# A change to a kernel

A Trainium2 kernel in raw Bass. Each change is traced through the code before it is run; then its result is given, and at the end why.

## The inputs

The reference program's inputs, by name, type and shape:

~~~text
L0_attn_x: float32 [16, 512, 128]
L0_attn_Wq: float32 [128, 128]
L0_attn_Wk: float32 [128, 32]
L0_attn_Wv: float32 [128, 32]
L0_attn_Wo: float32 [128, 128]
L0_ffn_Win: float32 [128, 64]
L0_ffn_bin_: float32 [64]
L0_ffn_W1: float32 [64, 16]
L0_ffn_b1: float32 [64, 16]
L0_ffn_W2: float32 [64, 16]
L0_ffn_b2: float32 [64]
L0_ffn_Wout: float32 [64, 128]
L0_ffn_bout: float32 [128]
L1_attn_W_toP: float32 [128, 64]
L1_attn_W_U: float32 [128, 64, 4]
L1_attn_W_F: float32 [128, 64]
L1_attn_W_V: float32 [64, 4]
L1_attn_W_lam: float32 [64, 64]
L1_attn_B_mat: float32 [64, 64]
L1_attn_C_mat: float32 [64, 64]
L1_attn_W_fromP: float32 [64, 128]
L1_ffn_gate_w: float32 [8, 128]
L1_ffn_w1: float32 [8, 128, 512]
L1_ffn_w2: float32 [8, 512, 128]
~~~

## The kernel

This version passes the check below. Parts that the changes do not touch are left out, as marked.

~~~python
from contextlib import ExitStack
import concourse.bass as bass
from concourse import mybir
F32 = mybir.dt.float32
BF16 = mybir.dt.bfloat16
U32 = mybir.dt.uint32
F32R = mybir.dt.float32r
ALU = mybir.AluOpType
ACT = mybir.ActivationFunctionType
AX = mybir.AxisListType
P = 128
NB = 16
T = 512
D = 128
C = T // P
EPS = 1e-5
NH, NKV = 16, 4
HD = D // NH
GH = NH // NKV
SCALE = HD ** -0.5
PARTS = 3
KEPT = [PARTS - j for j in range(PARTS)]
KFIRST = [sum(KEPT[:j]) for j in range(PARTS)]
KQ = sum(KEPT) * HD
KM = KQ + 2
HALF = P // 2
MASKED = -1.0e38
M = 64
# ... lines 29 to 31 left out
E = 8
F = 512
FC = F // P
K = 2 * T // E
PR = 64
W = 2
TURNS = NB // W
# ... lines 39 to 42 left out
class Constants:
    def __init__(self, nc, w, sb, sem):
        self.nc, self.w, self.h = nc, w, {}
        h = self.h
        for n, s, d in [
            ("nb1p", [P, HT], F32), ("w2d", [P, HT, M], F32), ("woutz", [P, W, D], F32), ("gbias", [P, len(HV)], F32),
            ("yrow", [P, D], F32), ("cosk", [W * NKV * HD, T], F32), ("sink", [W * NKV * HD, T], F32),
            ("selb", [P, 2 * P], BF16), ("maskb", [P, P], BF16),
            ("wtf", [P, P], F32), ("wlam", [P, PR], F32), ("bmat", [PR, PR], F32), ("wcw", [P, D], F32),
            ("b1w2", [P, HT], F32), ("csum", [P, len(HV)], F32), ("wv4", [P, M * 4], F32), ("ct", [PR, PR], F32),
        ]:
            h[n] = sb(n, s, d)
        packs = []
        for name, columns in (("pack", PACK), ("pack_late", PACK_LATE)):
            pack, first = sb(name, [P, sum(c for _, c in columns)], F32), 0
            for n, c in columns:
                h[n] = pack[:, first:first + c]
                first += c
            packs.append((pack[:], w[name]))
        self.of_ffn = [packs[0], (h["yrow"][:], w["bout"].to_broadcast([P, D]))]
        self.of_rope = [packs[1], (h["cosk"][:], w["cosk"]), (h["sink"][:], w["sink"])]
        self.of_scan = [(h["wv4"][:], w["wv4"].to_broadcast([P, M * 4])), (h["wtf"][:, M:P], w["wf"]), (h["wlam"][PR:P, :], w["wlam"]),
# ... lines 65 to 71 stand in the diff
            sp.dma_start(xres[:, i * W:(i + 1) * W, :].rearrange("p n (c d) -> p n c d", c=C),
                         self.w["x"][i * W:(i + 1) * W].rearrange("n (c p) d -> p n c d", p=P)).then_inc(x_in[i], 16)
        load_x(0)
        for dst, src in self.of_ffn:
            sp.dma_start(dst, src).then_inc(self.ffn_in, 16)
# ... lines 77 to 83 left out
    def arrived(self, eng):
        eng.wait_ge(self.ffn_in, 16 * len(self.of_ffn))
    def prepare(self, dve, bank):
        v, h = self.nc.vector, self.h
        b1w2, csum = h["b1w2"], h["csum"]
        self.arrived(dve)
# ... lines 90 to 92 left out
        for x, made in enumerate(HV.values()):
            part = v.tensor_reduce(csum[:, x:x + 1], b1w2[:, 0:made], AX.X, ALU.add)
# ... lines 95 to 101 left out
        for b in range(W):
            half = slice(b * M, (b + 1) * M)
            v.tensor_copy(h["woutz"][half, b, :], h["wout2"][half, :])
        v.tensor_scalar(h["yrow"][:], h["yrow"][:], 0.5, None, ALU.mult)
        dve.wait_ge(self.gbias_full, 1)
        v.tensor_scalar(h["gbias"][:], bank[:, 0:len(HV)], 0.5, None, ALU.mult).then_inc(self.prepared, 1)
        dve.wait_ge(self.prepared, 1)
    def fold_bias(self, pe, bank):
        pe.wait_ge(self.biased, 1)
        pe.matmul(bank[:, 0:len(HV)], self.h["pairsum"][:], self.h["csum"][:], start=True, stop=True).then_inc(self.gbias_full, 1)
# ... lines 112 to 118 stand in the diff
        v.tensor_reduce(h["wtf"][:, 0:M], h["wu"][:].rearrange("p (m a) -> p m a", a=4), AX.X, ALU.add).then_inc(self.wt_done, 1)
        dve.wait_ge(self.wt_done, 1)
        v.tensor_tensor(h["wtf"][:, 0:M], h["wtf"][:, 0:M], h["wtop"][:], ALU.add)
        dve.wait_ge(self.wc_full, 1)
        v.tensor_copy(h["wcw"][PR:P, :], bank[PR:P, 0:D]).then_inc(self.scan_done, 1)
        dve.wait_ge(self.scan_done, 1)
    def fold_out(self, pe, bank):
        pe.wait_ge(self.scan_in, 16 * len(self.of_scan))
        pe.matmul(bank[PR:P, 0:D], self.h["ct"][:], self.h["wcw"][0:PR, :], start=True, stop=True).then_inc(self.wc_full, 1)
class Norm:
    def __init__(self, nc, name, sb, sem, h, xres):
        self.nc, self.h, self.xres = nc, h, xres
        self.stats = sb(name + "_stats", [P, W * C, 6], F32)
        self.mv = sb(name + "_mv", [P, W * C, 2], F32)
        self.vare = sb(name + "_vare", [P, W * C], F32)
        self.less = sb(name + "_less", [P, W * C], F32)
        self.rstd = sb(name + "_rstd", [P, W * C], F32)
        self.shift = sb(name + "_shift", [P, W * C], F32)
        self.xhat = [sb(f"{name}_xhat{b}", [P, T], F32) for b in range(W)]
        self.stats_done, self.mv_done = sem(name + "_stats_done"), sem(name + "_mv_done")
        self.var_done, self.rstd_done, self.shift_done = sem(name + "_var_done"), sem(name + "_rstd_done"), sem(name + "_shift_done")
        self.xhat_done = sem(name + "_xhat_done")
        self.dve_turn, self.pool_turn = sem(name + "_dve_turn"), sem(name + "_pool_turn")
# ... lines 142 to 192 left out
class Gate:
    def __init__(self, nc, sb, sem, h, probs, bank):
        self.nc, self.h, self.probs, self.bank = nc, h, probs, bank
        self.each = probs[:].rearrange("p c (n e) -> p (c n) e", e=E)
        self.mx = sb("mx", [P, C * NB], F32)
        self.den = sb("den", [P, C * NB], F32)
        self.rden = sb("rden", [P, C * NB], F32)
        self.scored, self.read, self.maxed, self.lessened = sem("scored"), sem("scores_read"), sem("maxed"), sem("lessened")
        self.exp_done, self.summed, self.inverted = sem("exp_done"), sem("summed"), sem("inverted")
        self.probs_done = sem("probs_done")
    def tensor(self, pe, i, b, xhat_t):
        if b == 0:
            after(pe, self.read, i)
        for c in range(C):
            at = (b * C + c) * E
            mm = pe.matmul(self.bank[:, at:at + E], xhat_t[:, c * P:(c + 1) * P], self.h["gw"][:], start=True, stop=True)
        mm.then_inc(self.scored, 1)
    def keep(self, dve, i):
        dve.wait_ge(self.scored, (i + 1) * W)
        self.nc.vector.tensor_copy(self.probs[:, :, bass.ds(i * W * E, W * E)].rearrange("p c (b e) -> p b c e", b=W),
                                   self.bank[:, 0:W * C * E].rearrange("p (b c e) -> p b c e", b=W, c=C)).then_inc(self.read, 1)
# ... lines 214 to 216 left out
    def softmax(self, dve):
        v = self.nc.vector
        dve.wait_ge(self.read, TURNS)
        v.tensor_reduce(self.mx[:], self.each, AX.X, ALU.max).then_inc(self.maxed, 1)
# ... lines 221 to 223 left out
        v.tensor_reduce(self.den[:], self.each, AX.X, ALU.add).then_inc(self.summed, 1)
# ... lines 225 to 233 left out
def after(eng, sem, value):
    if not (isinstance(value, int) and value <= 0):
        eng.wait_ge(sem, value)
# ... lines 237 to 244 left out
        turn(r + 4, r + 3, r + 2, r + 1)
    turn(None, TURNS - 1, TURNS - 2, TURNS - 3)
    turn(None, None, TURNS - 1, TURNS - 2)
    turn(None, None, None, TURNS - 1)
def unrolled(turn):
# ... lines 250 to 256 stand in the diff
    gbias = h["gbias"][:, at:at + 1]
    with ExitStack() as tmp:
        t = lambda n, s, d: tmp.enter_context(nc.sbuf_tensor(f"{name}_{n}", s, d))
        s = lambda n: sem(f"{name}_{n}")
        bank = lambda n: tmp.enter_context(nc.psum_tensor(f"{name}_{n}_ps", [P, T], F32))
        if qkv:
            norm1 = Norm(nc, "n1", t, s, h, xres)
        norm2 = Norm(nc, "n2", t, s, h, xres)
        xhat_t = [t(f"xhat_t{b}", [P, T], F32) for b in range(W)]
        xhat2_t = [t(f"xhat2_t{b}", [P, T], F32) for b in range(W)]
# ... lines 267 to 273 stand in the diff
        xt2_ps = s_ps if qkv else y_ps
        x_loaded = s("x_loaded")
        xt_full, xt_read, s_full, s_read, hid_done, hid_a_done, hid_used = (
            s("xt_full"), s("xt_read"), s("s_full"), s("s_read"), s("hid_done"), s("hid_a_done"), s("hid_used"))
        g_read, bias_added, y_full, x_added, xt2_full, xt2_read = (
            s("g_read"), s("bias_added"), s("y_full"), s("x_added"), s("xt2_full"), s("xt2_read"))
        bias_turn = s("bias_turn")
        if qkv:
            KR = NKV * HD
            TILES = [(f"q{b}", P) for b in range(W)] + [("k", W * KR)]
            NT = len(TILES)
            OUT = [16] * W + [16 * W * PARTS]
            rot = {}
            for n, rows in TILES:
                rot[n] = dict(a=t(f"{n}a", [rows, T], F32), b=t(f"{n}b", [rows, T], F32),
                              parts=t(f"{n}parts", [rows, PARTS, T], BF16))
# ... lines 290 to 298 left out
        with nc.Block() as block:
            @block.sync
            def _(sp):
                if qkv:
                    constants.load(sp, xres, x_in)
                    for i in range(TURNS):
                        sp.wait_ge(x_in[i], 16)
                        sp.sem_inc(x_loaded, 1)
                def parts(i):
# ... lines 308 to 312 left out
                    for b in range(W):
                        rows = loads.k_dram[i * W + b].rearrange("(x p) t -> p x t", p=KR)
# ... lines 315 to 323 left out
                if qkv:
                    due = [(u, g) for u in range(2) for g in range(NKV)]
                    for i in range(TURNS):
                        parts(i)
                        if i == 1:
                            for u in range(2):
                                sp.wait_ge(loads.keys_set, u + 1)
# ... lines 331 to 345 left out
            def _(pe):
                def channels(i):
                    for j in range(HT):
                        for b in range(W):
# ... lines 350 to 353 left out
                            mm = pe.matmul(g_ps[b * M:(b + 1) * M, :], h["w2d"][:, j, :], hid[b][j][:],
                                           start=(j == 0), stop=(j == HT - 1))
                            if b == W - 1:
                                mm.then_inc(hid_used, 1)
                def output(i, tail):
                    pe.wait_ge(g_read, i + 1)
                    for b in range(W):
                        if qkv and tail is not None:
                            after(pe, rope_read, tail * 2 * NT)
                        for c in range(C):
                            mm = pe.matmul(y_ps[b][:, c * P:(c + 1) * P], g_t[:, c * P:(c + 1) * P], h["woutz"][:, b, :],
                                           start=True, stop=True)
                        mm.then_inc(y_full, 1)
# ... lines 367 to 374 left out
                def keys(i):
                    for j, wt in enumerate(("wk", "wks")):
                        pe.wait_ge(rope_read, i * 2 * NT + j + 1)
                        for b in range(W):
                            mm = pe.matmul(r_ps[j][b * KR:(b + 1) * KR, :], h[wt][:], xhat2_t[b][:], start=True, stop=True)
                        mm.then_inc(rope_full, 1)
                def values(i):
                    pe.wait_ge(rope_read, i * 2 * NT + 3)
                    for b in range(W):
                        for c in range(C):
                            mm = pe.matmul(r_ps[2][:, (b * C + c) * KR:(b * C + c + 1) * KR], xhat2_t[b][:, c * P:(c + 1) * P], h["wv"][:],
                                           start=True, stop=True)
                    mm.then_inc(v_full, 1)
# ... lines 388 to 391 left out
                def turn_first(head):
                    for b in range(W):
                        pe.wait_ge(norm1.xhat_done, head * W + b + 1)
                        transpose_chunks(pe, xt_ps[b], norm1.xhat[b], h["ident"]).then_inc(xt_full, 1)
                def project_in(head):
                    for b in range(W):
                        pe.wait_ge(xt_read, head * W + b + 1)
                        pe.matmul(s_ps[b][:], h["win2"][:], xhat_t[b][:], start=True, stop=True).then_inc(s_full, 1)
# ... lines 400 to 403 left out
                def turn_qkv(ahead, head, middle, tail):
                    if is_first(middle):
                        pe.wait_ge(constants.prepared, 1)
# ... lines 407 to 425 left out
                def turn_gate(ahead, head, middle, tail):
# ... lines 427 to 440 left out
                if qkv:
                    constants.arrived(pe)
                    constants.fold_bias(pe, r_ps[1])
                pipeline(pe, turn_qkv if qkv else turn_gate)
# ... lines 445 to 450 stand in the diff
            def _(act):
                a = nc.scalar
                def split(tail, steps):
                    for x in steps:
# ... lines 455 to 462 left out
                def turn(ahead, head, middle, tail):
                    if qkv and is_first(middle):
                        act.wait_ge(constants.prepared, 1)
# ... lines 466 to 472 left out
                    if head is not None:
                        for b in range(W):
                            act.wait_ge(xt_full, head * W + b + 1)
                            a.activation(xhat_t[b][:], xt_ps[b][:], ACT.Copy).then_inc(xt_read, 1)
                    if qkv and tail is not None and not is_first(tail):
                        split(tail - 1, LATE)
                    if head is not None:
                        for b in range(W):
                            act.wait_ge(s_full, head * W + b + 1)
                            a.activation(s_in[b][:], s_ps[b][:], ACT.Identity, bias=h["bin2"][:]).then_inc(s_read, 1)
                        for b in range(W):
                            act.wait_ge(s_read, head * W + b + 1)
# ... lines 485 to 511 left out
            def _(pool):
# ... lines 513 to 532 left out
                def turn(ahead, head, middle, tail):
                    if head is not None:
                        if qkv and is_first(head):
                            pool.wait_ge(constants.prepared, 1)
# ... lines 537 to 559 left out
            def _(dve):
                v = nc.vector
                def hidden(i, *parts):
                    for j in range(made):
                        for b in parts:
                            dve.wait_ge(s_read, i * W + b + 1)
# ... lines 566 to 568 left out
                def rope(i, x):
                    n, rows = TILES[x]
                    after(dve, parts_out[x], i * OUT[x])
                    for j, (dst, tab) in enumerate((("a", "cos"), ("b", "sin"))):
                        dve.wait_ge(rope_full, (i * NT + x) * 2 + j + 1)
                        v.tensor_tensor(rot[n][dst][:], r_ps[(2 * x + j) % 4][0:rows, :], h[tab + n[0]][:], ALU.mult).then_inc(rope_read, 1)
                def turn(ahead, head, middle, tail):
                    if ahead is not None and (qkv or not is_first(ahead)):
                        if qkv and isinstance(ahead, int):
                            dve.wait_ge(x_in[ahead], 16)
                        elif qkv:
                            dve.wait_ge(x_loaded, ahead + 1)
# ... lines 581 to 583 left out
                    if qkv and is_first(tail):
                        dve.wait_ge(constants.rope_in, 16 * len(constants.of_rope))
                    if middle is not None:
                        dve.wait_ge(bias_added, middle + 1)
                        for b in range(W):
                            dve.wait_ge(y_full, middle * W + b + 1)
                            v.tensor_tensor(xres[:, middle * W + b, :], y_ps[b][:], xres[:, middle * W + b, :], ALU.add).then_inc(x_added, 1)
# ... lines 591 to 599 left out
                    if qkv and tail is not None:
                        dve.wait_ge(v_full, tail + 1)
                        v.tensor_copy(v_all[:, bass.ds(tail * W, W), :],
                                      r_ps[2][:, 0:W * C * KR].rearrange("p (b x) -> p b x", b=W)).then_inc(v_read, 1)
                    if not qkv and tail is not None and not is_first(tail):
                        gate.keep(dve, tail - 1)
                    if not qkv and ahead is not None and not is_first(ahead):
                        norm1.apply_dve(dve, ahead, xt_full)
# ... lines 608 to 613 stand in the diff
class Loads:
    def __init__(self, sb, sem, q_dram, k_dram):
        self.q_dram, self.k_dram = q_dram, k_dram
        self.qr = [sb(f"qr{u}", [P, NH // 2 * T], BF16) for u in range(2)]
        self.kr = [sb(f"kr{u}", [P, NKV * T], BF16) for u in range(2)]
        self.arrived = [[sem(f"qk_in{u}{g}") for g in range(NKV)] for u in range(2)]
        self.keys_set = sem("keys_set")
    def clear(self, eng):
        for u in range(2):
            eng.memset(self.kr[u][:], 1.0).then_inc(self.keys_set, 1)
    def load(self, sp, n, u, g):
        q = self.q_dram[n].rearrange("(r g a s) t -> s g r a t", g=NKV, a=2, s=2)
        k = self.k_dram[n].rearrange("(r h) t -> r h t", h=NKV)
        for half in range(2):
            for j, kept in enumerate(KEPT):
                at = half * HALF + KFIRST[j] * HD
                sp.dma_start(self.qr[u][at:at + kept * HD, g * 2 * T:(g + 1) * 2 * T].rearrange("r (a t) -> r a t", a=2),
                             q[half, g, 0:kept * HD]).then_inc(self.arrived[u][g], 16)
            sp.dma_start(self.kr[u][half * HALF:half * HALF + KQ, g * T:(g + 1) * T], k[:, g, :]).then_inc(self.arrived[u][g], 16)
LA = 3
X_TILES = [[(0, j, 0)] for j in range(GH)] + [[(1, j, 0), (3, j, 384)] for j in range(GH)] + \
          [[(2, i, 0), (2, i + 2, 256)] for i in range(GH // 2)]
NX = len(X_TILES)
S_TILES = [(3, (0, 1)), (3, (2, 3)), (2, (0, 1)), (2, (2, 3)), (1, (0, 1, 2, 3)), (0, (0, 1, 2, 3))]
NS = len(S_TILES)
S_AFTER = {0: 0, 2: 1, 3: 2, 5: 3, 6: 4, 8: 5}
NG = NKV // 2
# ... lines 641 to 647 stand in the diff
        ps = lambda n, s, d: tmp.enter_context(nc.psum_tensor(f"at_{n}_ps", s, d))
        s = lambda n: sem(f"at_{n}")
# ... lines 650 to 669 stand in the diff
        pool_turn = s("pool_turn")
        def schedule(eng, first, step, flush):
            first()
            step(0, 0, 0)
            with eng.Fori(0, NB // 2 - 2) as i:
# ... lines 675 to 685 left out
        FIRST, LAST = (0, 0, 0), (NB - 1, 1, NB // 2 - 1)
        def use(n, g, rows):
            if is_first(n):
                return LA - 1 + g + (0 if rows else 1)
# ... lines 690 to 692 left out
        with nc.Block() as block:
            @block.sync
            def _(sp):
                def maxima(n, u, r, g):
                    sp.wait_ge(m2_done, n * NKV + g + 1)
                    sp.dma_start(m_dram[u].rearrange("a r q -> r a q")[g * GH * C:(g + 1) * GH * C], m_parts[g % 2][:]).then_inc(m_stored, 16)
                    sp.wait_ge(m_stored, (n * NKV + g + 1) * 16)
                    for half in range(2):
                        sp.dma_start(qr[u][half * HALF + KQ:half * HALF + KM, g * 2 * T:(g + 1) * 2 * T].rearrange("a (x t) -> a x t", x=2),
                                     m_dram[u].rearrange("a (g x s c) q -> s g a x (c q)", g=NKV, x=2, s=2)[half, g]).then_inc(m_in[u][g], 16)
                def first():
                    for g in range(LA - 1):
                        maxima(*FIRST, g)
                def step(n, u, r):
                    for g in range(NKV):
                        ahead = later(n, u, r, g, LA - 1)
                        if ahead is not None:
                            maxima(*ahead)
                        if not (isinstance(n, int) and n + 2 >= NB):
                            sp.wait_ge(x_full, (n * NKV + g + 1) * NX)
                            loads.load(sp, n + 2, u, g)
# ... lines 714 to 739 stand in the diff
                    after(pe, x_read, (n * NKV + g) * NX + i - 1)
                    rows = slice(i % 2 * HALF, i % 2 * HALF + KM)
                    for c, j, at in X_TILES[i]:
                        q0 = (g * 2 + j // 2) * T
                        mm = pe.matmul(x_ps[i % 2][:, at:at + T - c * P], kr[u][rows, g * T + c * P:g * T + (c + 1) * P],
                                       qr[u][rows, q0 + c * P:q0 + T], start=True, stop=True)
                    mm.then_inc(x_full, 1)
                def weigh(n, u, g, chunks):
                    if chunks[0] == 0 and g == 0:
                        pe.wait_ge(va_done, n + 1)
                    if chunks[0] == 0 and g % 2 == 0:
                        after(pe, o_copied, n * NG + g // 2)
# ... lines 752 to 754 left out
                    for c, j, i, at in order:
                        mm = pe.matmul(o_ps[32 * j:32 * j + 32, c * P:T], va[u][:, c, g, :], p_sb[g % 2][:, i, at:at + T - c * P],
                                       start=(c == 0 and g % 2 == 0), stop=(c == 3 and g % 2 == 1))
                    if chunks[-1] == 3:
                        mm.then_inc(pv_done, 1)
                def max_rows(n, u, r, g, at):
                    pe.wait_ge(s_read, (n * NKV + g + 1) * NS)
                    after(pe, misc_read, at)
                    pe.transpose(misc[0:GH * C, 0:P], negmax[u][:, g * GH:(g + 1) * GH, :].rearrange("p j c -> p (j c)"),
                                 h["ident"][:]).then_inc(misc_full, 1)
# ... lines 765 to 768 left out
                def turn_normal(at):
                    pe.wait_ge(misc_read, at)
                    for c in range(C):
                        mm = pe.transpose(misc[:, c * P:(c + 1) * P], o_n[:, c, :], h["ident"][:])
                    mm.then_inc(misc_full, 1)
                def project(at):
                    pe.wait_ge(misc_read, at)
                    for c in range(C):
                        mm = pe.matmul(misc[:, c * P:(c + 1) * P], o_nt[:, c * P:(c + 1) * P], h["wo"][:], start=True, stop=True)
                    mm.then_inc(misc_full, 1)
                def step(n, u, r):
                    for g in range(NKV):
                        ahead, ahead_rows = later(n, u, r, g, LA), later(n, u, r, g, LA - 1)
# ... lines 782 to 788 stand in the diff
                                weigh(n, u, g - 1, WEIGH[i])
                            elif i in WEIGH and not is_first(n):
                                weigh(n - 1, 1 - u, NKV - 1, WEIGH[i])
                            if i == MISC_AT and g == 3:
                                turn_output(n, 0, use(n, g, False))
                            elif i == MISC_AT and not is_first(n):
                                if g == 0:
                                    turn_output(n - 1, 1, use(n, g, False))
                                elif g == 1:
                                    turn_normal(use(n, g, False))
# ... lines 799 to 809 stand in the diff
                    for chunks in WEIGH.values():
                        weigh(n, u, NKV - 1, chunks)
                    turn_output(n, 1, done)
                    turn_normal(done + 1)
                    project(done + 2)
                first()
# ... lines 816 to 819 left out
            def _(act):
                a = nc.scalar
                def copy_rows(n, g, at):
                    act.wait_ge(misc_full, at + 1)
                    after(act, m2_done, n * NKV + g - 1)
                    a.activation(m_row[g % 2][:], misc[0:GH * C, 0:P], ACT.Copy).then_inc(misc_read, 1)
# ... lines 826 to 831 left out
                def step(n, u, r):
                    for g in range(NKV):
                        ahead_rows = later(n, u, r, g, LA - 1)
                        after(act, pv_done, n * NKV + g - 1)
                        for i in range(NX):
                            act.wait_ge(x_full, (n * NKV + g) * NX + i + 1)
                            a.activation(p_sb[g % 2][:, i, :], x_ps[i % 2][:], ACT.Exp, scale=SCALE).then_inc(x_read, 1)
# ... lines 839 to 846 left out
                def first():
# ... lines 848 to 855 left out
            def _(pool):
# ... lines 857 to 873 left out
                def step(n, u, r):
                    for g in range(NKV):
                        ahead_rows = later(n, u, r, g, LA - 1)
                        for i in range(1, NX, 2):
                            pool.wait_ge(x_read, (n * NKV + g) * NX + i + 1)
# ... lines 879 to 888 left out
                def first():
# ... lines 890 to 897 left out
                    pool.wait_ge(ones_done, 2)
                    values(0, 0, 0)
                    for g in range(LA - 1):
                        max_parts(0, g, g)
                schedule(pool, first, step, lambda: next_norm.root(pool, 0))
# ... lines 903 to 919 stand in the diff
                    v.reciprocal(rden[:], o[:, :, :, DEN:DEN + 2]).then_inc(o_rden, 1)
                    dve.wait_ge(o_rden, n * NG + p + 1)
                    for x in range(2):
                        first = (2 * p + x) * GH * HD
                        norm = v.tensor_tensor(o_n[:, :, first:first + GH * HD].rearrange("p c (j d) -> p c j d", d=HD),
                                               o[:, :, :, x * HD:(x + 1) * HD],
                                               rden[:, :, :, x].unsqueeze(3).to_broadcast([P, C, GH, HD]), ALU.mult)
                    norm.then_inc(misc_read, 1)
                def add_output(n, at):
                    dve.wait_ge(misc_full, at + 1)
                    v.tensor_tensor(xres[:, n, :], misc[:], xres[:, n, :], ALU.add).then_inc(misc_read, 1)
                def step(n, u, r):
                    for g in range(NKV):
# ... lines 933 to 939 stand in the diff
                            normalise(n - 1, 1, use(n, g, False))
# ... lines 941 to 949 stand in the diff
                    normalise(LAST[0], 1, done)
                    next_norm.apply_dve(dve, 0, None)
                    add_output(LAST[0], done + 2)
                schedule(dve, first, step, flush)
def split_weights(nc, block, sb, sem, h, weights, keep_rows):
    raw = [sb(f"raw{j}", [P, E, F], F32) for j in range(len(weights))]
# ... lines 956 to 976 left out
BY_PE = tuple(k for k in range(E) if k not in BY_DMA)
def choose_tokens(nc, sb, sem, h, probs, name, keep_rows, weights=None):
    local = sb(f"{name}_local", [K, NB * E], F32)
    rows = sb(f"{name}_rows", [K, NB * E], U32)
    weight = sb(f"{name}_weight", [K, NB * E], F32)
    with ExitStack() as tmp:
# ... lines 983 to 992 left out
        with nc.Block() as block:
# ... lines 994 to 1009 left out
            def _(dve):
# ... lines 1011 to 1028 left out
                v.tensor_copy(rows[:], tps[1][:]).then_inc(tables, 1)
# ... lines 1030 to 1032 left out
def experts_layer(nc, sem, h, xres, xn_dram, sum_dram, probs, name, out, weights=None, next_norm=None):
    U = 2
    S = E
# ... lines 1036 to 1038 left out
    with ExitStack() as tmp:
        t = lambda n, s, d: tmp.enter_context(nc.sbuf_tensor(f"{name}_{n}", s, d))
        ps = lambda n, s: tmp.enter_context(nc.psum_tensor(f"{name}_{n}_ps", s, F32))
# ... lines 1042 to 1049 left out
        local, rows, weight = choose_tokens(nc, lambda n, sh, d: tmp.enter_context(nc.sbuf_tensor(n, sh, d)), sem, h, probs, name,
                                            keep_rows, weights)
        loc_c, wgt_c = two("loc_c", [K, U], F32), two("wgt_c", [K, U], F32)
        x_in = [[t(f"x_in{k}{u}", [K, D], F32) for u in range(U)] for k in range(S)]
# ... lines 1054 to 1102 left out
        with nc.Block() as block:
            @block.gpsimd
            def _(pool):
                AHEAD = 4
                def gather(i, k):
                    after(pool, t_full, i * S + k - AHEAD + 1)
                    for u in range(U):
                        at = (i * U + u) * E + k
                        nc.gpsimd.indirect_dma_start(
                            out=x_in[k][u][:], out_offset=None, in_=xn_dram,
                            in_offset=bass.IndirectOffsetOnAxis(ap=rows[:, at:at + 1], axis=0)).then_inc(gathered[k][u], 16)
# ... lines 1114 to 1135 left out
            def _(pe):
                def transpose(i, k, q):
                    after(pe, xl_done, q)
                    for u in range(U):
                        pe.wait_ge(gathered[k][u], i * 16 + 16)
                        mm = pe.transpose(t_ps[:, u * K:(u + 1) * K], x_in[k][u][:], h["ident"][:])
                    mm.then_inc(t_full, 1)
                def up(i, k, q):
                    pe.wait_ge(xl_done, q + 1)
                    pairs = [(h["w1_hi"], x_hi), (h["w1_hi"], x_lo), (h["w1_lo"], x_hi)]
                    for half in range(2):
                        after(pe, gelu_done, (q - 1) * 2 + half + 1)
                        for f in range(HC):
                            at = (half * HC + f) * P
                            for j, (w1, x) in enumerate(pairs):
                                mm = pe.matmul(h_ps[half][:, f, :], w1[:, k, at:at + P], x[k % 2][:], start=(j == 0), stop=(j == len(pairs) - 1))
                        mm.then_inc(h_full, 1)
                def down(i, k, q):
                    after(pe, yt_read, q)
                    pairs = [(h["w2_hi"], hid_hi), (h["w2_hi"], hid_lo), (h["w2_lo"], hid_hi)]
                    for f in range(FC):
                        if f % HC == 0:
                            pe.wait_ge(hl_done, q * 2 + f // HC + 1)
                        for j, (w2, x) in enumerate(pairs):
                            mm = pe.matmul(yt_ps[:], w2[:, k, f * D:(f + 1) * D], x[k % 2][:, f, :], start=(f == 0 and j == 0),
                                           stop=(f == FC - 1 and j == len(pairs) - 1))
                    mm.then_inc(yt_full, 1)
                def transpose_back(i, k, q):
                    pe.wait_ge(yt_read, q + 1)
                    after(pe, yl_done, q)
                    for u in range(U):
                        mm = pe.transpose(y_ps[:, u, :], y_t[k % 2][:, u * K:(u + 1) * K], h["ident"][:])
                    mm.then_inc(y_full, 1)
                def give_back(i, k, q):
# ... lines 1170 to 1175 left out
                    for u in range(U):
                        pe.matmul(acc[u][:], y_hi[k % 2][:, u, :], hot[k % 2][:, u, :], start=(k == BY_PE[0]), stop=False, skip_group_check=True)
                        mm = pe.matmul(acc[u][:], y_lo[k % 2][:, u, :], hot[k % 2][:, u, :], start=False, stop=(k == BY_PE[-1]),
                                       skip_group_check=True)
                    mm.then_inc(returned, 1)
# ... lines 1181 to 1190 left out
            def _(act):
# ... lines 1192 to 1195 left out
                def gelu(i, k, q):
                    for half in range(2):
# ... lines 1198 to 1200 left out
                        a.activation(hid_hi[k % 2][:, half * HC:(half + 1) * HC, :], h_ps[half][:], ACT.Gelu).then_inc(gelu_done, 1)
# ... lines 1202 to 1228 left out
            def _(dve):
# ... lines 1230 to 1233 left out
                def split_hid(i, k, q):
                    for half in range(2):
                        chunks = slice(half * HC, (half + 1) * HC)
                        dve.wait_ge(gelu_done, q * 2 + half + 1)
# ... lines 1238 to 1288 left out
def scan_layer(nc, sem, h, xres, xn_dram, probs, norm1):
    with ExitStack() as tmp:
        t = lambda n, s, d: tmp.enter_context(nc.sbuf_tensor(f"sc_{n}", s, d))
        s = lambda n: sem(f"sc_{n}")
        bank = lambda n: tmp.enter_context(nc.psum_tensor(f"sc_{n}_ps", [P, T], F32))
# ... lines 1294 to 1299 left out
        xt_ps, tf_ps, y_ps = [[bank(f"{n}{b}") for b in range(W)] for n in ("xt", "tf", "y")]
# ... lines 1301 to 1307 left out
        with nc.Block() as block:
# ... lines 1309 to 1318 left out
            def _(pe):
                def turn(ahead, head, middle, tail):
# ... lines 1321 to 1327 left out
                    if head is not None:
                        for b in range(W):
# ... lines 1330 to 1332 left out
                            transpose_chunks(pe, xt_ps[b], norm1.xhat[b], h["ident"]).then_inc(xt_full, 1)
# ... lines 1334 to 1341 left out
                    if middle is not None:
                        for b in range(W):
                            pe.wait_ge(scanned, middle * W + b + 1)
                            for c in range(C):
                                mm = pe.matmul(y_ps[b][:, c * P:(c + 1) * P], ts[middle % 2][b][:, c * P:(c + 1) * P], h["wcw"][:], start=True, stop=True)
                            mm.then_inc(y_full, 1)
                    if tail is not None:
                        for b in range(W):
                            pe.wait_ge(norm2.xhat_done, tail * W + b + 1)
                            transpose_chunks(pe, xt_ps[b], norm2.xhat[b], h["ident"]).then_inc(xt2_full, 1)
# ... lines 1352 to 1358 left out
            def _(act):
                a = nc.scalar
                def turn(ahead, head, middle, tail):
# ... lines 1362 to 1365 left out
                    if head is not None:
                        for b in range(W):
                            act.wait_ge(xt_full, head * W + b + 1)
                            a.activation(xhat_t[b][:], xt_ps[b][:], ACT.Copy).then_inc(xt_read, 1)
# ... lines 1370 to 1378 left out
                    if tail is not None:
                        for b in range(W):
                            act.wait_ge(xt2_full, tail * W + b + 1)
                            a.activation(xhat2_t[b][:], xt_ps[b][:], ACT.Copy).then_inc(xt2_read, 1)
# ... lines 1383 to 1393 left out
            def _(dve):
                v = nc.vector
                def turn(ahead, head, middle, tail):
# ... lines 1397 to 1405 left out
                    if middle is not None:
                        for b in range(W):
                            dve.wait_ge(y_full, middle * W + b + 1)
                            v.tensor_tensor(xres[:, middle * W + b, :], y_ps[b][:], xres[:, middle * W + b, :], ALU.add).then_inc(x_added, 1)
# ... lines 1410 to 1416 left out
def program(nc, w, out):
    with ExitStack() as ctx:
        sb = lambda n, s, d: ctx.enter_context(nc.sbuf_tensor(n, s, d))
        sem = lambda n: ctx.enter_context(nc.semaphore(n))
        dram = lambda n, s, d: nc.dram_tensor(n, s, d, kind="Internal").ap()
        q_dram = dram("q_parts", [NB, PARTS * P, T], BF16)
        k_dram = dram("k_parts", [NB, KQ * NKV, T], BF16)
        xn_dram = dram("xn", [NB * T, D], F32)
        sum_dram = [dram(f"sums{u}", [NB * T, D], F32) for u in range(2)]
        xres = sb("xres", [P, NB, T], F32)
        v_all = sb("v_all", [P, NB, C * 32], F32)
        probs = sb("probs", [P, C, NB * E], F32)
        x_in = [sem(f"x_in{i}") for i in range(TURNS)]
        constants = Constants(nc, w, sb, sem)
        h = constants.h
        def layer(build, *args, **kw):
            sems = []
            def sem(n):
                sems.append(nc.alloc_semaphore(name=n))
                return sems[-1]
            build(nc, sem, h, xres, *args, **kw)
            nc.clear_and_free_semaphores(sems)
            nc.all_engine_barrier()
# ... lines 1440 to 1447 stand in the diff
        layer(experts_layer, xn_dram, sum_dram, probs, "e1", None, weights=(w["w1e"], w["w2e"]), next_norm=of_scan)
        layer(scan_layer, xn_dram, probs, of_scan)
        layer(experts_layer, xn_dram, sum_dram, probs, "e2", out)
_OUTS = [((16, 512, 128), 'float32')]
def layouts(i):
    import numpy as np
    a = {k: np.ascontiguousarray(v) for k, v in i.items()}
    half = HD // 2
    wq = a["L0_attn_Wq"].reshape(D, NH, HD).transpose(0, 2, 1)
    wk = a["L0_attn_Wk"].reshape(D, NKV, HD).transpose(0, 2, 1)
    swap = np.r_[half:HD, 0:half]
# ... lines 1459 to 1482 left out
    at = np.arange(P)
# ... lines 1484 to 1513 left out
~~~

## The check

Each version is built for the chip and then run in the instruction-level simulator with its race detector on. The run must end, and the outputs must be finite and agree with the reference within bounds. A version can fail by a data race, a semaphore race, a deadlock, NaN or inf, wrong values, a read of memory that it has not written, or a refusal by the build. The simulator fills memory that was never written with NaN and refuses most reads of bytes that still belong to an earlier tile.

## Change 1, to the kernel above

~~~diff
--- before.py
+++ after.py
@@ -65,7 +65,7 @@
                         (h["bmat"][:], w["bmat"]), (h["ct"][:], w["ct"]), (h["wcw"][0:PR, :], w["wfromp"])]
         self.ffn_in, self.rope_in, self.scan_in = sem("ffn_in"), sem("rope_in"), sem("scan_in")
         self.zeroed, self.folded, self.summed, self.biased = sem("zeroed"), sem("folded"), sem("summed"), sem("biased")
-        self.gbias_full, self.prepared = sem("gbias_full"), sem("prepared")
+        self.gbias_full, self.prepared, self.masks_set = sem("gbias_full"), sem("prepared"), sem("masks_set")
         self.wu_done, self.wt_done, self.wc_full, self.scan_done = sem("wu_done"), sem("wt_done"), sem("wc_full"), sem("scan_done")
     def load(self, sp, xres, x_in):
         def load_x(i):
@@ -112,7 +112,7 @@
     def prepare_scan(self, dve, bank):
         v, h = self.nc.vector, self.h
         v.tensor_copy(h["selb"][:], h["self"][:])
-        v.tensor_copy(h["maskb"][:], h["maskf"][:])
+        v.tensor_copy(h["maskb"][:], h["maskf"][:]).then_inc(self.masks_set, 1)
         dve.wait_ge(self.scan_in, 16 * len(self.of_scan))
         v.tensor_tensor(h["wu"][:], h["wu"][:], h["wv4"][:], ALU.mult).then_inc(self.wu_done, 1)
         dve.wait_ge(self.wu_done, 1)
@@ -250,7 +250,7 @@
     at = lambda n: n if 0 <= n < TURNS else None
     for n in range(TURNS + 3):
         turn(at(n), at(n - 1), at(n - 2), at(n - 3))
-def mlp_layer(nc, sem, h, xres, tail_kind, name, x_in=None, constants=None, loads=None, v_all=None,
+def mlp_layer(nc, sem, h, xres, tail_kind, name, x_in=None, constants=None, loads=None, tops=None, v_all=None,
               xn_dram=None, probs=None, norm1=None):
     qkv = tail_kind == "qkv"
     made, at = HV[tail_kind], list(HV).index(tail_kind)
@@ -267,7 +267,10 @@
         s_in = [t(f"s{b}", [P, T], F32) for b in range(W)]
         hid = [[t(f"hid{b}{j}", [P, T], F32) for j in range(HT)] for b in range(W)]
         g_t = t("g_t", [P, T], F32)
-        xt_ps, s_ps = [bank(f"xt{b}") for b in range(W)], [bank(f"s{b}") for b in range(W)]
+        if qkv:
+            xt_ps, s_ps = [[pair[:, b * T:(b + 1) * T] for b in range(W)] for pair in tops.s_ps]
+        else:
+            xt_ps, s_ps = [bank(f"xt{b}") for b in range(W)], [bank(f"s{b}") for b in range(W)]
         r_ps = [bank(f"r{j}") for j in range(4)]
         g_ps = xt_ps[0] if qkv else r_ps[1]
         y_ps = [r_ps[3], r_ps[0]]
@@ -445,6 +448,9 @@
                 if qkv:
                     pe.wait_ge(rope_read, TURNS * 2 * NT)
                     constants.fold_out(pe, r_ps[3])
+                    pe.wait_ge(constants.masks_set, 1)
+                    for k in range(NS):
+                        tops.scores(pe, 0, 0, 0, 0, k, 0)
                 else:
                     score(TURNS - 1)
             @block.scalar
@@ -608,6 +614,8 @@
                 pipeline(dve, turn)
                 if qkv:
                     constants.prepare_scan(dve, r_ps[3])
+                    for k in range(NS):
+                        tops.reduce(dve, 0, 0, 0, 0, k)
                 else:
                     gate.keep(dve, TURNS - 1)
                     gate.softmax(dve)
@@ -641,7 +649,45 @@
 DEN = 2 * HD
 WEIGH = {1: (0,), 4: (1,), 7: (2, 3)}
 ROWS_AT, OUTPUT_AT, MISC_AT, PARTS_AT = 4, 7, 9, 7
-def attention(nc, sem, h, xres, loads, v_all, next_norm):
+class Maxima:
+    def __init__(self, nc, sb, ps, sem, h, loads):
+        self.nc, self.h, self.loads = nc, h, loads
+        self.s_ps = [ps(f"s{j}", [P, 2 * T], F32) for j in range(2)]
+        self.negmax = [sb(f"negmax{u}", [P, NH, C], F32) for u in range(2)]
+        self.s_full, self.s_read = sem("s_full"), sem("s_read")
+    def scores(self, pe, n, u, r, g, k, first):
+        h, s_ps, qr, kr = self.h, self.s_ps, self.loads.qr, self.loads.kr
+        if k == 0:
+            pe.wait_ge(self.loads.arrived[u][g], (r + 1) * 2 * (PARTS + 1) * 16)
+        c, heads = S_TILES[k]
+        w = (c + 1) * P
+        after(pe, self.s_read, (n * NKV + g) * NS + k - 1)
+        for a in range(len(heads) // 2):
+            pair = []
+            for half in (first, 1 - first):
+                rows = slice(half * HALF, half * HALF + KQ)
+                q0 = (g * 2 + (heads[0] + 2 * a) // 2) * T + c * P
+                pair.append((slice(half * HALF, (half + 1) * HALF), half * T + a * w))
+                pe.matmul(s_ps[k % 2][:, half * T + a * w:half * T + (a + 1) * w], qr[u][rows, q0:q0 + P],
+                          kr[u][rows, g * T:g * T + w], start=True, stop=False)
+            for x in range(2):
+                for rows, at in pair:
+                    at += w - P + x * HALF
+                    mm = pe.matmul(s_ps[k % 2][:, at:at + HALF], h["selb"][rows, x * P:(x + 1) * P],
+                                   h["maskb"][rows, x * HALF:(x + 1) * HALF], start=False, stop=x == 1)
+        mm.then_inc(self.s_full, 1)
+    def reduce(self, dve, n, u, r, g, k):
+        c, heads = S_TILES[k]
+        w, h0 = (c + 1) * P, g * GH + heads[0]
+        dve.wait_ge(self.s_full, (n * NKV + g) * NS + k + 1)
+        scored = self.s_ps[k % 2][:].rearrange("p (s x) -> p s x", s=2)[:, :, 0:len(heads) // 2 * w]
+        if len(heads) == 2:
+            out = self.negmax[u][:, h0:h0 + 2, c]
+        else:
+            scored = scored.rearrange("p s (a w) -> p a s w", w=w)
+            out = self.negmax[u][:, h0:h0 + GH, c].rearrange("p (a s) -> p a s", s=2)
+        self.nc.vector.tensor_reduce(out, scored, AX.X, ALU.max, negate=True).then_inc(self.s_read, 1)
+def attention(nc, sem, h, xres, loads, tops, v_all, next_norm):
     m_dram = nc.dram_tensor("row_max", [2, 2, NH * C, P], BF16, kind="Internal").ap()
     with ExitStack() as tmp:
         t = lambda n, s, d: tmp.enter_context(nc.sbuf_tensor(f"at_{n}", s, d))
@@ -650,20 +696,19 @@
         qr, kr, qk_in = loads.qr, loads.kr, loads.arrived
         va = [t(f"va{u}", [P, C, NKV, 32], F32) for u in range(2)]
         p_sb = [t(f"p{j}", [P, NX, T], F32) for j in range(2)]
-        negmax = [t(f"negmax{u}", [P, NH, C], F32) for u in range(2)]
+        negmax, s_read = tops.negmax, tops.s_read
         m_row = [t(f"m_row{j}", [GH * C, P], F32) for j in range(2)]
         m_parts = [t(f"m_parts{j}", [GH * C, 2, P], BF16) for j in range(2)]
         o_t = [t(f"o_t{j}", [P, T], F32) for j in range(2)]
         rden = t("rden", [P, C, GH, 2], F32)
         o_n = t("o_n", [P, C, D], F32)
         o_nt = t("o_nt", [P, T], F32)
-        s_ps = [ps(f"s{j}", [P, 2 * T], F32) for j in range(2)]
         x_ps = [ps(f"x{j}", [P, T], F32) for j in range(2)]
         o_ps = ps("o", [P, T], F32)
         misc = ps("misc", [P, T], F32)
         m_in = [[s(f"m_in{u}{g}") for g in range(NKV)] for u in range(2)]
         ones_done, va_done = s("ones_done"), s("va_done")
-        s_full, s_read, x_full, x_read = s("s_full"), s("s_read"), s("x_full"), s("x_read")
+        x_full, x_read = s("x_full"), s("x_read")
         p_masked, pv_done, o_copied, o_rden = s("p_masked"), s("pv_done"), s("o_copied"), s("o_rden")
         misc_full, misc_read = s("misc_full"), s("misc_read")
         m1_done, m2_done, m_stored = s("m1_done"), s("m2_done"), s("m_stored")
@@ -714,26 +759,6 @@
                 schedule(sp, first, step, lambda: None)
             @block.tensor
             def _(pe):
-                def scores(n, u, r, g, k, first):
-                    if k == 0:
-                        pe.wait_ge(qk_in[u][g], (r + 1) * 2 * (PARTS + 1) * 16)
-                    c, heads = S_TILES[k]
-                    w = (c + 1) * P
-                    after(pe, s_read, (n * NKV + g) * NS + k - 1)
-                    for a in range(len(heads) // 2):
-                        pair = []
-                        for half in (first, 1 - first):
-                            rows = slice(half * HALF, half * HALF + KQ)
-                            q0 = (g * 2 + (heads[0] + 2 * a) // 2) * T + c * P
-                            pair.append((slice(half * HALF, (half + 1) * HALF), half * T + a * w))
-                            pe.matmul(s_ps[k % 2][:, half * T + a * w:half * T + (a + 1) * w], qr[u][rows, q0:q0 + P],
-                                      kr[u][rows, g * T:g * T + w], start=True, stop=False)
-                        for x in range(2):
-                            for rows, at in pair:
-                                at += w - P + x * HALF
-                                mm = pe.matmul(s_ps[k % 2][:, at:at + HALF], h["selb"][rows, x * P:(x + 1) * P],
-                                               h["maskb"][rows, x * HALF:(x + 1) * HALF], start=False, stop=x == 1)
-                    mm.then_inc(s_full, 1)
                 def less_max(n, u, r, g, i):
                     if i == 0:
                         pe.wait_ge(m_in[u][g], (r + 1) * 2 * 16)
@@ -782,7 +807,7 @@
                         for i in range(NX):
                             less_max(n, u, r, g, i)
                             if ahead is not None and i in S_AFTER:
-                                scores(*ahead, S_AFTER[i], (i + 1) % 2)
+                                tops.scores(pe, *ahead, S_AFTER[i], (i + 1) % 2)
                             if i == ROWS_AT and ahead_rows is not None:
                                 max_rows(*ahead_rows, use(n, g, True))
                             if i in WEIGH and g:
@@ -799,11 +824,10 @@
                                 else:
                                     project(use(n, g, False))
                 def first():
-                    for g in range(LA):
+                    for g in range(1, LA):
+                        max_rows(*FIRST, g - 1, g - 1)
                         for k in range(NS):
-                            scores(*FIRST, g, k, 0)
-                        if g:
-                            max_rows(*FIRST, g - 1, g - 1)
+                            tops.scores(pe, *FIRST, g, k, 0)
                 def flush():
                     n, u, r = LAST
                     done = use(n, NKV - 1, False) + 1
@@ -903,17 +927,6 @@
             @block.vector
             def _(dve):
                 v = nc.vector
-                def maxima(n, u, r, g, k):
-                    c, heads = S_TILES[k]
-                    w, h0 = (c + 1) * P, g * GH + heads[0]
-                    dve.wait_ge(s_full, (n * NKV + g) * NS + k + 1)
-                    scored = s_ps[k % 2][:].rearrange("p (s x) -> p s x", s=2)[:, :, 0:len(heads) // 2 * w]
-                    if len(heads) == 2:
-                        out = negmax[u][:, h0:h0 + 2, c]
-                    else:
-                        scored = scored.rearrange("p s (a w) -> p a s w", w=w)
-                        out = negmax[u][:, h0:h0 + GH, c].rearrange("p (a s) -> p a s", s=2)
-                    v.tensor_reduce(out, scored, AX.X, ALU.max, negate=True).then_inc(s_read, 1)
                 def normalise(n, p, at):
                     dve.wait_ge(misc_full, at + 1)
                     o = misc[:].rearrange("p (c j e) -> p c j e", c=C, e=32)
@@ -933,7 +946,7 @@
                         ahead = later(n, u, r, g, LA)
                         if ahead is not None:
                             for k in range(NS):
-                                maxima(*ahead, k)
+                                tops.reduce(dve, *ahead, k)
                         if g == 3:
                             normalise(n, 0, use(n, g, False))
                         elif g == 0 and not is_first(n):
@@ -941,9 +954,9 @@
                         elif g == 2 and not is_first(n):
                             add_output(n - 1, use(n, g, False))
                 def first():
-                    for g in range(LA):
+                    for g in range(1, LA):
                         for k in range(NS):
-                            maxima(*FIRST, g, k)
+                            tops.reduce(dve, *FIRST, g, k)
                 def flush():
                     done = use(LAST[0], NKV - 1, False) + 1
                     moments(dve, next_norm, 0)
@@ -1440,8 +1453,10 @@
         of_ffn, of_scan = (Norm(nc, n, sb, sem, h, xres) for n in ("ffn_n1", "scan_n1"))
         with ExitStack() as both:
             loads = Loads(lambda n, s, d: both.enter_context(nc.sbuf_tensor(n, s, d)), sem, q_dram, k_dram)
-            layer(mlp_layer, "qkv", "m1", x_in=x_in, constants=constants, loads=loads, v_all=v_all)
-            layer(attention, loads, v_all, of_ffn)
+            tops = Maxima(nc, lambda n, s, d: both.enter_context(nc.sbuf_tensor(n, s, d)),
+                          lambda n, s, d: both.enter_context(nc.psum_tensor(n, s, d)), sem, h, loads)
+            layer(mlp_layer, "qkv", "m1", x_in=x_in, constants=constants, loads=loads, tops=tops, v_all=v_all)
+            layer(attention, loads, tops, v_all, of_ffn)
         layer(mlp_layer, "gate", "m2", xn_dram=xn_dram, probs=probs, norm1=of_ffn)
         for n in ("w1_hi", "w1_lo", "w2_hi", "w2_lo"):
             h[n] = sb(n, [P, E, F], F32R)
~~~

### Trace

1. Inventory, in diff order.
   - `Constants` gains semaphore `masks_set`; the `maskb` copy increments it.
   - `mlp_layer` gains `tops`. In the qkv case `xt_ps` and `s_ps` become halves of `tops.s_ps[0]` and `tops.s_ps[1]`.
   - The qkv PE tail gains six `tops.scores` calls; the DVE tail gains six `tops.reduce` calls.
   - Class `Maxima` holds `s_ps` (2 x [128, 1024] fp32), `negmax`, `s_full`, `s_read`.
   - `attention` drops its own copies, takes `tops`, calls the methods, and both `first()` loops run g = 1, 2 with `max_rows` moved ahead of the scores.
   - `program` builds `tops` inside `both` and passes it to both layers.

2. PSUM space. Each `Maxima.s_ps` tensor has 1024 x 4 = 4096 bytes per partition, two banks, so four in all. The qkv layer adds `r_ps`, four banks: 8 of 8. Attention has 4 + 2 (`x_ps`) + 1 (`o`) + 1 (`misc`) = 8. The gate layer runs after `both` closes: 2 + 2 + 4 = 8. Each half `b * T:(b + 1) * T` is 2048 bytes, one whole bank, so no former single-bank matmul output crosses a bank.

3. Shapes and types of the views. The comprehension over two pairs yields two lists of two, unpacked as `xt_ps` and `s_ps`. Their elements are sliced access patterns, later indexed again (`xt_ps[b][:]`, `g_ps[b * M:(b + 1) * M, :]`). `Constants` already stores `pack[:, first:first + c]` in `h[n]` and indexes it with `h["ident"][:]`, so indexing a slice is in use. `g_ps = xt_ps[0]` and `xt2_ps = s_ps` keep their meaning.

4. SBUF. `negmax` is 2 x 16 x 4 x 4 = 512 bytes per partition, now also alive during m1. That growth is small, and `HT` and the packs are not printed, so no total is formed.

5. Names and semaphores. `tops` uses the program's `sem`, so `s_full` and `s_read` are not in any layer's `sems` list and `clear_and_free_semaphores` after m1 leaves them at 6. The mlp's own are `m1_s_full` and `m1_s_read`, distinct names. `NS` and `S_TILES` are module globals resolved at call time. Call `scores(pe, 0, 0, 0, 0, k, 0)` matches (pe, n, u, r, g, k, first); `*ahead` supplies four values, as before. The printed lines of `attention` have no remaining use of bare `s_full` or `s_ps`.

6. Are the masks ready for PE? DVE writes `selb`, then `maskb` with `.then_inc(self.masks_set, 1)`; PE waits `masks_set` 1 before any score. `selb` has no increment of its own. The Trainium skill's VectorE page says the next op does not start until the pipe empties, though a next op that is not held starts earlier, and that this drain is no visibility fence for a same-engine read. Here the reader sits behind the completion of the later `maskb` copy on a strict FIFO queue, so `selb`'s earlier stream has ended. The semaphore of the second copy covers both.

7. Are q and k ready? `scores` with k = 0 waits `arrived[0][0]` for (0 + 1) * 2 * 4 * 16 = 128. One `loads.load` issues 2 x (3 + 1) = 8 DMAs of 16, which is 128, the full sum. Could the load be issued only in attention? There, SP loads only `n + 2`; the `due` list in the mlp covers u = 0, 1 and all g. Its issue lines are left out, but attention formerly waited for the same 128 with no other issuer. Rows read are `half * 64` to `+48` (KQ = 6 x 8 = 48), below the row-max rows 48 and 49, which attention writes later.

8. Does score k = 0 overwrite something still being read in `tops.s_ps[0]`? Bank half 0 carries xt0 and `g_ps`. `output(15 // 2 = 7)` waits `g_read` 8, the last, so `g_ps` has been read. For half 1, `project_in(7)` waits `xt_read` up to 16. Both precede the tail on PE.

9. Score k = 1 writes `tops.s_ps[1]`, the former `s_ps` and `xt2_ps`. `s_ps` holds head outputs that ACT reads; afterwards the norm2 transposes land there and ACT copies them into `xhat2_t`. The tail waits `rope_read` TURNS * 2 * NT = 8 * 6 = 48. The final rope products come from matmuls that read `xhat2_t[b]` of the last turn. The `xt2_read` wait stands in left-out PE lines, but `keys` and `values` need that data, and a completed copy into `xhat2_t` is also a completed read of the bank. The 48 wait therefore puts PE behind those reads.

10. Does another engine touch these banks during the scores? `constants.fold_out` uses `r_ps[3]`, as does DVE's `wcw` copy; v reads are in `r_ps[2]`. All are other tensors. ACT's late `split` works on the rotated SBUF tiles.

11. Deadlock at the tail. PE: rope wait, `fold_out` (raises `wc_full`), wait `masks_set`, scores. DVE: `masks_set`, `wu_done`, `wt_done`, wait `wc_full`, `scan_done`, reduces. `wc_full` comes before PE waits on `masks_set`, and `masks_set` is raised before DVE waits on `wc_full`: no cycle. Scores 0 and 1 have bounds -1 and 0 and skip; score 2 needs `s_read` 1 from reduce 0; score 5 needs 4. Reduce k needs `s_full` k + 1. The last pair ends at 6 and 6.

12. Accumulation bits. Each a-group opens with `start=True` over its columns, and the masks add with `start=False` before the next group opens in the same bank. The two halves sit in separate banks, so the two 64-row tiles never share one. Old bits from transposes are cleared by the start over all 128 output partitions. Stop flags are moved unchanged.

13. Attention `first()` on PE. g = 1: `max_rows(..., 0, 0)` waits `s_read` 6, already met, reads `negmax[0]` heads 0 to 3, and writes `misc`. Scores of g = 1: k = 0 waits `s_read` 5, k = 5 waits 10. g = 2: `max_rows(..., 1, 1)` waits `s_read` 12 and `misc_read` 1, then scores 12 to 17. DVE reduces for g = 1 wait `s_full` 7 to 12 and depend on nothing later. `misc_read` 1 comes from ACT's row copy after `misc_full` 1; ACT's `first` is left out, though `copy_rows` itself needs only that and a skipped `m2_done` bound. Two row transposes still precede `step`, matching `use` = LA - 1 = 2.

14. Overlap on `negmax`: the PE transpose of g = 0 reads heads 0 to 3 while DVE writes heads 4 to 7; for g = 1 against g = 2 they are heads 4 to 7 and 8 to 11. Disjoint bytes.

15. The removed g = 0 work in attention took its `qk_in[0][0]` wait along. PE has already met 128 in m1, and the layer barrier follows. `less_max` additionally waits `m_in`. The first overwrite of `qr[0]` comes after `x_full` 10, behind all g = 0 scores.

16. Weighing: no fault found. The riskiest new access is PE writing score tiles over the banks of `xt2_ps` and `g_ps` in m1; `pe.wait_ge(rope_read, TURNS * 2 * NT)` together with `pe.wait_ge(g_read, i + 1)` closes it. What remains uncertain lies in ACT's unseen `first` and unseen uses of removed names. A pass is forecast.

Verdict before the run: it passes the check (chance of passing: 88 in 100).

### Result

The version passed the check. It also gave the right result on a Trainium2 chip.

## Why change 1 passed

A near version failed with a data race:

~~~text
RaceCondition: Single-core race (core 0)
READ(maskb) without proper synchronization with prior op WRITE(maskb) which is DVE instruction #460, but this READ is only synchronized with DVE instructions through #457.
Prior Instruction I-2253 : DVE TensorCopy out=[dt.bfloat16@maskb_set:[[128, 128], [1, 128]]] in=[dt.float32@pack_set+866:[[1739, 128], [1, 128]]] 
Current Instruction I-784 :  PE Matmult out=[dt.float32@s0_set+384:[[1024, 128], [1, 64]]] in=[dt.bfloat16@maskb_set:[[128, 64], [1, 64]], dt.bfloat16@selb_set:[[256, 64], [1, 128]]] start_tensor_calc=False stop_tensor_calc=False tile_size=(64, 128) tile_position=(0, 0) 
~~~

From that version to this one:

~~~diff
--- before.py
+++ after.py
@@ -66,5 +66,5 @@
         self.ffn_in, self.rope_in, self.scan_in = sem("ffn_in"), sem("rope_in"), sem("scan_in")
         self.zeroed, self.folded, self.summed, self.biased = sem("zeroed"), sem("folded"), sem("summed"), sem("biased")
-        self.gbias_full, self.prepared = sem("gbias_full"), sem("prepared")
+        self.gbias_full, self.prepared, self.masks_set = sem("gbias_full"), sem("prepared"), sem("masks_set")
         self.wu_done, self.wt_done, self.wc_full, self.scan_done = sem("wu_done"), sem("wt_done"), sem("wc_full"), sem("scan_done")
     def load(self, sp, xres, x_in):
@@ -113,5 +113,5 @@
         v, h = self.nc.vector, self.h
         v.tensor_copy(h["selb"][:], h["self"][:])
-        v.tensor_copy(h["maskb"][:], h["maskf"][:])
+        v.tensor_copy(h["maskb"][:], h["maskf"][:]).then_inc(self.masks_set, 1)
         dve.wait_ge(self.scan_in, 16 * len(self.of_scan))
         v.tensor_tensor(h["wu"][:], h["wu"][:], h["wv4"][:], ALU.mult).then_inc(self.wu_done, 1)
@@ -449,4 +449,5 @@
                     pe.wait_ge(rope_read, TURNS * 2 * NT)
                     constants.fold_out(pe, r_ps[3])
+                    pe.wait_ge(constants.masks_set, 1)
                     for k in range(NS):
                         tops.scores(pe, 0, 0, 0, 0, k, 0)
~~~

Moving the g = 0 scores into m1 put PE reads of `maskb` and `selb` in the same block as the DVE copies that write them. Formerly a layer ended in between, with `nc.all_engine_barrier()`.

In the tail, PE passes `pe.wait_ge(rope_read, TURNS * 2 * NT)` and `fold_out`. Both waits can be met before DVE has run the mask copies at the start of `prepare_scan`: `rope_read` reaches 48 in the rope work, and `scan_in` counts DMAs. `wc_full` goes from PE to DVE, so it gives PE no order.

The passing version adds `.then_inc(self.masks_set, 1)` to the `maskb` copy and `pe.wait_ge(constants.masks_set, 1)` before the scores.

Without them the run reports READ(maskb) by PE I-784 against DVE #460, with PE synchronized only through #457. The output `s0_set+384`, 64 columns wide, fits score k = 0: c = 3, w = 512, w - P = 384, half 0, x = 0. That #457 is the last DVE instruction known through `rope_read` is likely, not named.

The rule comes from the code and message: a cross-engine read needs a barrier or a wait from which the write's completion follows, such as one raised by the write or by a later compute instruction of its engine. `selb` is copied earlier on the same queue, and the one semaphore sufficed in the check.

The trace in hindsight. The forecast was right. Step 6 decided it: it tied the `maskb` increment to the PE wait ahead of every score, the exact order the near version lacks. Step 11 showed that this wait adds no cycle with `wc_full`. Step 16 ranked the bank reuse as riskier, while the near run broke on the masks.

Recounted: 128 for `arrived`, KQ 48, `rope_read` 48, NX 10, `s_read` bounds 5 and 10 for g = 1, eight PSUM banks.

Steps 7, 9 and 13 leaned on left-out lines (the issue of `due`, the `xt2_read` wait, ACT's `first`), and step 4 formed no SBUF total. The pass settles those for the check, and the chip gave the right result. Step 6 covers `selb` by queue order, without an increment of its own.

To carry over. When work moves from one layer to the tail of the layer before it, list every operand that the barrier used to cover, constants included, and check that each cross-engine read has a wait from which the write's completion follows, such as one raised by the write or by a later compute instruction of its engine.
